# A change to a kernel

A Trainium2 kernel in raw Bass. Each change is traced through the code before it is run; then its result is given, and at the end why.

## The inputs

From the reference program:

~~~python
kernel_name = 'mk_perceiver_d4_seqx_r8_6fdcb4'
~~~

The reference program's inputs, by name, type and shape:

~~~text
x: float32 [16, 64, 128]
ctx_1024: float32 [16, 1601, 128]
mask_BxS2_bf1: bool [16, 1601]
L0_attn_w_qkv: float32 [128, 384]
L0_attn_b_qkv: float32 [384]
L0_attn_w_out: float32 [128, 128]
L0_attn_b_out: float32 [128]
L0_ffn_w_gate: float32 [352, 128]
L0_ffn_w_up: float32 [352, 128]
L0_ffn_w_down: float32 [128, 352]
L1_xattn_Wq: float32 [128, 1024]
L1_xattn_Wk: float32 [128, 1024]
L1_xattn_Wv: float32 [128, 1024]
L1_xattn_Wo: float32 [1024, 128]
L1_xattn_bo: float32 [128]
L1_attn_Wk: float32 [128, 128]
L1_attn_bk: float32 [128]
L1_attn_Wv: float32 [128, 512]
L1_attn_bv: float32 [512]
L1_attn_Wf: float32 [512, 128]
L1_attn_bf: float32 [128]
L1_ffn_gate_w: float32 [8, 128]
L1_ffn_fc1_w: float32 [8, 512, 128]
L1_ffn_fc1_b: float32 [8, 1, 512]
L1_ffn_fc2_w: float32 [8, 512, 128]
L1_ffn_fc2_b: float32 [8, 1, 128]
L2_xattn_w_q: float32 [128, 1024]
L2_xattn_w_k: float32 [128, 1024]
L2_xattn_w_v: float32 [128, 1024]
L2_xattn_w_o: float32 [1024, 128]
L2_attn_weight: float32 [2048, 128]
L2_ffn_w_router: float32 [8, 128]
L2_ffn_b_router: float32 [8]
L2_ffn_w_experts: float32 [8, 128, 128]
L2_ffn_b_experts: float32 [8, 128]
L3_xattn_Wq: float32 [128, 128]
L3_xattn_bq: float32 [128]
L3_xattn_Wk: float32 [128, 128]
L3_xattn_bk: float32 [128]
L3_xattn_Wv: float32 [128, 128]
L3_xattn_bv: float32 [128]
L3_xattn_Wo: float32 [128, 128]
L3_xattn_bo: float32 [128]
L3_attn_w_qkv: float32 [3072, 128]
L3_attn_w_out: float32 [128, 1024]
L3_attn_b_out: float32 [128]
L3_ffn_router_w: float32 [128, 8]
L3_ffn_w1: float32 [8, 128, 128]
L3_ffn_w2: float32 [8, 128, 128]
L3_ffn_shared_gate_up: float32 [128, 256]
L3_ffn_shared_down: float32 [128, 128]
L3_ffn_shared_gate_w: float32 [128, 1]
~~~

## The kernel

This version passes the check below. Parts that the changes do not touch are left out, as marked.

~~~python
from contextlib import ExitStack
import concourse.bass as bass
from concourse import mybir
ALU = mybir.AluOpType
ACT = mybir.ActivationFunctionType
F32 = mybir.dt.float32
F32R = mybir.dt.float32r
I32 = mybir.dt.int32
U8 = mybir.dt.uint8
X = mybir.AxisListType.X
ds = bass.ds
B, S, D = 16, 64, 128
NT = B * S // 128
K = 1601
# ... lines 15 to 21 left out
ONE = 1
SEMS = 72
def settle(eng):
    eng.nop(nofuse=True)
class Link:
    def __init__(self, eng, sem, base=0):
        self.eng, self.sem, self.base, self.n = eng, sem, base, 0
# ... lines 29 to 45 left out
        self.ident = self.keep("ident", [128, 128])
# ... lines 47 to 53 left out
    def sem(self, name):
        self.used += 1
        return self.pool[self.used - 1]
    def credit(self, sems):
        for sem in sems:
# ... lines 59 to 63 left out
        for sem in used:
            self.nc.gpsimd.sem_clear(sem)
        self.credit(used)
    def sb(self, st, name, shape, dt=F32):
        self.n += 1
        return st.enter_context(self.nc.sbuf_tensor(f"{name}_{self.n}", shape, dt))
    def ps(self, st, name, shape, dt=F32):
        self.n += 1
        return st.enter_context(self.nc.psum_tensor(f"{name}_{self.n}", shape, dt))
# ... lines 73 to 78 left out
    loaded, made, filled = c.sem("x_loaded"), c.sem("const_made"), c.sem("const_filled")
    with nc.Block() as block:
        @block.sync
        def _(sp):
            sp.dma_start(c.x[:], c.dram["x"].rearrange("(t b) s d -> (b s) t d", b=2)).then_inc(loaded, 16)
            sp.wait_ge(loaded, 16 + ONE)
# ... lines 85 to 105 left out
        loaded = [c.sem("nat_loaded0"), c.sem("nat_loaded1")]
        turned, copied = c.sem("ctx_turned"), c.sem("ctx_copied")
        stored = [c.sem("trn_stored0"), c.sem("trn_stored1")]
        ctx = c.dram["ctx_1024"]
        with nc.Block() as block:
            def load(sp, b, j):
                n = K // 128
                sp.dma_start(nat[:, j, 0:n, :], ctx[ds(b, 1), 0:n * 128, :].rearrange("b (c p) d -> p (b c) d", p=128)
                             ).then_inc(loaded[j], 16)
                sp.dma_start(nat[0:K - n * 128, j, n, :],
                             ctx[ds(b, 1), n * 128:K, :].rearrange("b p d -> p (b d)")).then_inc(loaded[j], 16)
# ... lines 117 to 167 left out
        loaded, filled = c.sem("loaded"), c.sem("filled")
# ... lines 169 to 181 left out
            def _(pool):
                for out, value in fills:
                    pool.memset(out, value).then_inc(filled, 1)
                if fills:
                    pool.wait_ge(filled, len(fills) + ONE)
# ... lines 187 to 225 left out
            def _(pe):
                for t in range(NT):
                    pe.wait_ge(xn_ready, t + 1 + ONE)
                    pe.transpose(pt[:, t, :], c.xn[:, t, :], c.ident[:]).then_inc(turned, 1)
# ... lines 230 to 236 left out
            def _(pe):
                for n, (out, src) in enumerate(jobs):
                    if n >= 2:
                        pe.wait_ge(copied, n - 1 + ONE)
                    p, f = src.shape
                    pe.transpose(pt[n % 2][0:f, 0:p], src, c.ident[0:p, 0:p]).then_inc(turned, 1)
            @block.vector
            def _(dve):
                for n, (out, src) in enumerate(jobs):
                    p, f = src.shape
                    dve.wait_ge(turned, n + 1 + ONE)
                    dve.tensor_copy(out, pt[n % 2][0:f, 0:p]).then_inc(copied, 1)
                dve.wait_ge(copied, len(jobs) + ONE)
# ... lines 250 to 253 left out
        summed, copied = c.sem("summed"), c.sem("sum_copied")
# ... lines 255 to 266 left out
            def _(dve):
                for n, (out, terms) in enumerate(jobs):
                    p, f = out.shape
                    dve.wait_ge(summed, n + 1 + ONE)
                    dve.tensor_copy(out, pm[n % 2][0:p, 0:f]).then_inc(copied, 1)
                dve.wait_ge(copied, len(jobs) + ONE)
def head_blocks(c, st, lhsT, rhs, out):
    nc = c.nc
    spread = c.sb(st, "spread", [128, H, D])
# ... lines 276 to 278 left out
        def _(dve):
            for h in range(H):
                dve.tensor_scalar(spread[:, h, :], rhs, c.headmask[:, h:h + 1], None, ALU.mult
                                  ).then_inc(spread_done, 1)
            dve.wait_ge(spread_done, H + ONE)
# ... lines 284 to 290 left out
        made, by_dve, by_act = c.sem("bank_made"), c.sem("bank_by_dve"), c.sem("bank_by_act")
# ... lines 292 to 380 left out
def wide_cross_attention(c, wq, wk, wv, wo, bo, scale, masked):
# ... lines 382 to 387 left out
    AHEAD = 2
# ... lines 389 to 435 left out
        psB = c.ps(st, "psB", [128, 512])
# ... lines 437 to 448 left out
        STEPS = range(-AHEAD, UNITS + 1)
# ... lines 450 to 725 left out
def topk_cross_attention(c, N, QT, WkT, bk):
# ... lines 727 to 730 left out
    HALF = (K + 1) // 2
    KP = 2 * HALF
    LOW = -3.0e38
    TOPK = 32
    LISTS = 7
    with ExitStack() as st:
# ... lines 737 to 740 left out
        SS = c.sb(st, "SS", [128, 3, KP])
# ... lines 742 to 745 left out
        top = c.sb(st, "top", [128, 2, TOPK])
# ... lines 747 to 762 left out
        loaded = [c.sem("ctx_loaded0"), c.sem("ctx_loaded1")]
        filled, kp_ready, kt_ready, stat_ready = c.sem("filled"), c.sem("kp_ready"), c.sem("kt_ready"), c.sem("stat_ready")
# ... lines 765 to 1090 left out
        bias = c.sb(st, "biases", [128, 3])
# ... lines 1092 to 1111 left out
        made, summed, done = c.sem("cols_made"), c.sem("bias_summed"), c.sem("bias_done")
# ... lines 1113 to 1123 left out
            def _(pe):
                pe.wait_ge(made, 1 + ONE)
                pe.matmul(pb[:], cols[:], w, start=True, stop=True).then_inc(summed, 1)
# ... lines 1127 to 1130 left out
        summed, done = c.sem("proj_summed"), c.sem("proj_done")
        with nc.Block() as block:
            @block.tensor
            def _(pe):
                for n in range(0, B * S, 512):
                    pe.matmul(pp[:, n:n + 512], w, src[:, n:n + 512], start=True, stop=True).then_inc(summed, 1)
# ... lines 1137 to 1149 left out
    order, flagged = c.sem("mask_order"), c.sem("flagged")
# ... lines 1151 to 1174 left out
def small_attention(c, kind, W, Wq=None, bq=None, Wk=None, bk=None, M=None, scale=1.0, bv_row=None, Wf=None):
# ... lines 1176 to 1179 left out
    with ExitStack() as st:
# ... lines 1181 to 1193 left out
        if kind == "l1":
            G, GT = lanes("G", [128, 512]), lanes("GT", [128, 4, 128])
# ... lines 1196 to 1201 left out
        order = c.sem("order")
# ... lines 1203 to 1210 left out
        if kind in ("l0", "l1"):
# ... lines 1212 to 1488 left out
        bias = c.sb(st, "bias", [128, 3])
# ... lines 1490 to 1539 left out
def route(c, st, Wr, br, weights, cap=None):
    nc = c.nc
    coef = c.sb(st, "coef", [128, NT, E])
    with ExitStack() as s:
# ... lines 1544 to 1551 left out
        ps = c.ps(s, "logits", [128, NT * E])
        pc = c.ps(s, "counts", [128, 4, NT * E])
        made, order, logits, sub, expd = (c.sem(n) for n in ("made", "order", "logits", "sub", "expd"))
        picked, counted, done = c.sem("picked"), c.sem("counted"), c.sem("done")
        with nc.Block() as block:
            @block.gpsimd
            def _(pool):
# ... lines 1559 to 1562 left out
                link(pool.affine_select(out=tri[:], in_=tri[:], compare_op=ALU.is_ge, fill=0.0, base=0,
                                        pattern=[[1, 128]], channel_multiplier=-1))
# ... lines 1565 to 1579 left out
            def _(act):
                act.wait_ge(sub, 1 + ONE)
                act.activation(p[:], p[:], ACT.Exp).then_inc(expd, 1)
# ... lines 1583 to 1628 left out
def add_expert_bias(c, coef, b):
    nc = c.nc
    with ExitStack() as st:
        cT = c.sb(st, "coefT", [E, NT, 128])
        pb = c.ps(st, "pb", [128, NT, 128])
        summed, added = c.sem("bias_summed"), c.sem("bias_added")
# ... lines 1635 to 1637 left out
            def _(pe):
                for t in range(NT):
                    last = pe.matmul(pb[:, t, :], cT[:, t, :], b, start=True, stop=True)
                last.then_inc(summed, 1)
            @block.vector
            def _(dve):
                dve.wait_ge(summed, 1 + ONE)
                dve.tensor_tensor(c.x[:], c.x[:], pb[:], ALU.add).then_inc(added, 1)
                dve.wait_ge(added, 1 + ONE)
def experts(c, coef, w1, w2, C, func, b1=None):
    nc = c.nc
    turn = b1 is not None
    with ExitStack() as st:
# ... lines 1651 to 1656 left out
        psH = c.ps(st, "psH", [128, C, 512])
        psY = c.ps(st, "psY", [128, 2, 512])
        psX = c.ps(st, "psX", [128, 512])
        loaded = [c.sem("w_loaded0"), c.sem("w_loaded1")]
        w1_turned, w1_ready, coef_ready = c.sem("w1_turned"), c.sem("w1_ready"), c.sem("coef_ready")
        h_ready, h_done, y_ready, y_used = (c.sem(n) for n in ("h_ready", "h_done", "y_ready", "y_used"))
        with nc.Block() as block:
            def load(sp, e, j):
                sp.dma_start(w1n[:, j], w1[ds(e, 1)].rearrange("e (c p) d -> p (e c) d", p=128)
                             ).then_inc(loaded[j], 16)
                sp.dma_start(w2n[:, j], w2[ds(e, 1)].rearrange("e (c p) d -> p (e c) d", p=128)
                             ).then_inc(loaded[j], 16)
# ... lines 1669 to 1709 left out
            def _(act):
                with act.Fori(0, E // 2) as i:
                    for k in range(4):
# ... lines 1713 to 1716 left out
                        for q in range(C):
                            act.wait_ge(h_ready, (i * 4 + k) * C + (q + 1) + ONE)
                            act.activation(hT[:, k % 2, q, :], psH[:, q, :], func,
                                           bias=be[:, j, q:q + 1] if turn else 0.0).then_inc(h_done, 1)
# ... lines 1721 to 1767 left out
def stage_l2_ffn(c):
    nc, d = c.nc, c.dram
    with ExitStack() as st:
# ... lines 1771 to 1781 left out
        ps = c.ps(st, "psE", [128, 2, E * D])
        made, used = c.sem("made"), c.sem("used")
# ... lines 1784 to 1803 left out
def stage_l3_ffn(c):
    nc, d = c.nc, c.dram
    with ExitStack() as st:
# ... lines 1807 to 1821 left out
        made, gated, ready, summed, done = (c.sem(n) for n in ("made", "gated", "ready", "summed", "done"))
# ... lines 1823 to 1836 left out
            def _(act):
                act.wait_ge(made, 1 + ONE)
                act.activation(gate[:], psG[:], ACT.Silu).then_inc(gated, 1)
                act.activation(sg[:], psg[:], ACT.Sigmoid).then_inc(gated, 1)
# ... lines 1841 to 1856 left out
    link(dve.scalar_tensor_tensor(out=a, in0=v, scalar=-1.0, in1=v, op0=ALU.mult, op1=ALU.max))
    link(dve.tensor_scalar(q, a, 5.0, 2.0, ALU.is_gt, ALU.mult))
    for mid in (3.5, 2.5):
        link(dve.scalar_tensor_tensor(out=q, in0=a, scalar=mid, in1=q, op0=ALU.is_gt, op1=ALU.add))
    link(dve.tensor_scalar(q, q, 2.0, None, ALU.mult))
    for mid in (1.75, 1.25, 0.75, 0.25):
        link(dve.scalar_tensor_tensor(out=q, in0=a, scalar=mid, in1=q, op0=ALU.is_gt, op1=ALU.add))
# ... lines 1864 to 1866 left out
def stage_l0_ffn(c):
    nc, d = c.nc, c.dram
    I = 352
    IC = [(0, 128), (128, 128), (256, 96)]
    with ExitStack() as st:
# ... lines 1872 to 1886 left out
        def quantize_all(parts):
            order = c.sem("quant_order")
            with nc.Block() as block:
                @block.vector
                def _(dve):
                    link = Link(dve, order)
                    for v in parts:
                        p, n = v.shape[0], v.shape[1]
                        quantize(dve, link, v, a[0:p, 0:n, :], q[0:p, 0:n, :], s[0:p, 0:n, :], r[0:p, 0:n, :])
# ... lines 1896 to 1900 left out
        with ExitStack() as s2:
            pg = c.ps(s2, "pg", [128, 2, 512])
            pu = c.ps(s2, "pu", [128, 2, 512])
            made, silu, used = c.sem("made"), c.sem("silu"), c.sem("used")
            with nc.Block() as block:
                @block.tensor
                def _(pe):
                    for t in range(NT):
# ... lines 1909 to 1911 left out
                        pe.matmul(pu[:, t % 2, 0:I], xqT[:, t, :], wT[:, 1, :], start=True, stop=True
                                  ).then_inc(made, 1)
                @block.scalar
                def _(act):
                    for t in range(NT):
                        act.wait_ge(made, t + 1 + ONE)
                        act.activation(u[:, t, :], pg[:, t % 2, 0:I], ACT.Silu).then_inc(silu, 1)
                @block.vector
                def _(dve):
                    for t in range(NT):
                        dve.wait_ge(silu, t + 1 + ONE)
                        dve.tensor_tensor(h[:, t, :], u[:, t, :], pu[:, t % 2, 0:I], ALU.mult).then_inc(used, 1)
                    dve.wait_ge(used, NT + ONE)
        quantize_all([h[:].rearrange("p t (n b) -> p (t n) b", b=16)])
        turn_all(c, [(hT[0:n, k, t, :], h[:, t, o:o + n]) for k, (o, n) in enumerate(IC) for t in range(NT)])
        py = c.ps(st, "py", [128, NT, D])
        summed, added = c.sem("summed"), c.sem("added")
        with nc.Block() as block:
            @block.tensor
            def _(pe):
                for t in range(NT):
                    for k, (o, n) in enumerate(IC):
                        last = pe.matmul(py[:, t, :], hT[0:n, k, t, :], wdT[0:n, k, :], start=(k == 0), stop=(k == 2))
                last.then_inc(summed, 1)
            @block.vector
            def _(dve):
                dve.wait_ge(summed, 1 + ONE)
                dve.tensor_tensor(c.x[:], c.x[:], py[:], ALU.add).then_inc(added, 1)
                dve.wait_ge(added, 1 + ONE)
BIG = 1.0e30
def stage_l0_xattn(c):
# ... lines 1943 to 1962 stand in the diff
    with ExitStack() as st:
        ctxT = c.sb(st, "ctxT", [128, 2, 2, K])
        ctxsq = c.sb(st, "ctxsq", [128, 2, 2, K])
        xm2 = c.sb(st, "xm2", [128, 2, 128])
        dsq = c.sb(st, "dsq", [128, 2, K])
        dd = c.sb(st, "dd", [128, 2, K])
        sq = c.sb(st, "sq", [128, NT, D])
        bb = c.sb(st, "bb", [128, NT])
# ... lines 1971 to 1974 left out
        loaded = [[c.sem(f"loaded{u}{j}") for j in range(2)] for u in range(2)]
        order, xm2_ready = c.sem("order"), c.sem("xm2")
        sq_ready, made, clamped = signals("sq"), signals("made"), signals("clamped")
        rooted, stored = signals("rooted"), signals("stored")
        with nc.Block() as block:
            def load(sp, p, u):
                for j in range(2):
                    sp.dma_start(ctxT[:, u, j, :], c.ctxT[ds(p * 2 + j, 1)].rearrange("b p k -> p (b k)")
                                 ).then_inc(loaded[u][j], 16)
            @block.sync
            def _(sp):
                load(sp, 0, 0)
                load(sp, 1, 1)
                with sp.Fori(0, NT // 2 - 1) as i:
                    for u in range(2):
                        sp.wait_ge(made[u], i + 1 + ONE)
                        settle(sp)
                        load(sp, i * 2 + (2 + u), u)
            @block.gpsimd
            def _(pool):
                with pool.Fori(0, NT // 2) as i:
                    for u in range(2):
                        pool.wait_ge(made[u], i + ONE)
# ... lines 1998 to 2018 left out
            def _(dve):
                def tokens(p, u):
                    dve.tensor_scalar(xm2[:, u, :], c.xnT[:, ds(p * 128, 128)], -2.0, None, ALU.mult
                                      ).then_inc(xm2_ready, 1)
                def pairs(i, final):
                    link = Link(dve, order, i * 2 + 2)
                    for u in range(2):
                        link(dve.tensor_copy(bcur[:, u:u + 1], bb[:, ds(i * 2 + u, 1)]))
                        dve.wait_ge(rooted[u], i + ONE)
                        dve.wait_ge(made[u], i + 1 + ONE)
# ... lines 2029 to 2036 left out
                link = Link(dve, order)
                link(dve.tensor_tensor(sq[:], c.xn[:], c.xn[:], ALU.mult))
                link(dve.reduce_sum(bb[:], sq[:], axis=X))
# ... lines 2040 to 2043 left out
            def _(act):
                with act.Fori(0, NT // 2) as i:
                    for u in range(2):
                        act.wait_ge(clamped[u], i + 1 + ONE)
                        act.wait_ge(stored[u], i * 16 + ONE)
                        act.activation(dd[:, u, :], dsq[:, u, :], ACT.Sqrt).then_inc(rooted[u], 1)
                        act.wait_ge(rooted[u], i + 1 + ONE)
                        act.dma_start(dist[ds(i * 2 + u, 1)].rearrange("t p k -> p (t k)"), dd[:, u, :]
                                      ).then_inc(stored[u], 16)
                for u in range(2):
                    act.wait_ge(stored[u], 16 * (NT // 2) + ONE)
BLOCKS = 128 // B
ROWS = (K + BLOCKS - 1) // BLOCKS
FROM = [(r * ROWS, min(ROWS, K - r * ROWS)) for r in range(BLOCKS)]
CG = 16
def by_block(pool, link, tile, values):
    link(pool.memset(tile, values[-1]))
# ... lines 2061 to 2337 stand in the diff
    HALF = B * S // 2
    with ExitStack() as st:
        hi = c.sb(st, "hi", [128, B * S])
        lo = c.sb(st, "lo", [128, B * S])
        tmp = c.sb(st, "tmp", [128, HALF])
        row1 = c.sb(st, "row1", [128, len(KC)])
        inside = c.sb(st, "inside", [128, len(KC), B * S])
        ctxN = c.sb(st, "ctxN", [128, RING, len(KC), D])
        sumT = c.sb(st, "sumT", [128, B * S])
        psA = c.ps(st, "psA", [128, 2, 512])
        psX = c.ps(st, "psX", [128, NT, 128])
        ends, made, order = c.sem("ends"), c.sem("made"), c.sem("order")
        loaded = [c.sem(f"loaded{j}") for j in range(RING)]
        summed, copied, turned, done = (c.sem(n) for n in ("summed", "copied", "turned", "done"))
        with nc.Block() as block:
            def load(sp, b, j):
                n = K // 128
                sp.dma_start(ctxN[:, j, 0:n, :], c.dram["ctx_1024"][ds(b, 1), 0:n * 128, :].rearrange(
                    "b (c p) d -> p (b c) d", p=128)).then_inc(loaded[j], 16)
                sp.dma_start(ctxN[0:K - n * 128, j, n, :], c.dram["ctx_1024"][ds(b, 1), n * 128:K, :].rearrange(
                    "b p d -> p (b d)")).then_inc(loaded[j], 16)
            @block.sync
            def _(sp):
                sp.dma_start(hi[:], row_bcast(hi_dram)).then_inc(ends, 16)
                sp.dma_start(lo[:], row_bcast(lo_dram)).then_inc(ends, 16)
                for j in range(RING):
                    load(sp, j, j)
                with sp.Fori(0, B // RING - 1) as i:
                    for j in range(RING):
                        sp.wait_ge(summed, i * RING + (j + 1) + ONE)
                        settle(sp)
                        load(sp, i * RING + (RING + j), j)
            @block.gpsimd
            def _(pool):
                pool.iota(row1[:], pattern=[[128, len(KC)]], base=1, channel_multiplier=1,
                          allow_small_or_imprecise_dtypes=True).then_inc(made, 1)
            @block.vector
            def _(dve):
                link = Link(dve, order)
                dve.wait_ge(made, 1 + ONE)
# ... lines 2378 to 2385 left out
            def _(act):
                with act.Fori(0, NT) as i:
                    for j in range(2):
                        act.wait_ge(summed, i * 2 + (j + 1) + ONE)
                        act.activation(sumT[:, ds(i * 128 + j * S, S)], psA[:, j, 0:S], ACT.Copy).then_inc(copied, 1)
            @block.vector
            def _(dve):
                dve.wait_ge(turned, 1 + ONE)
                dve.tensor_tensor(c.x[:], c.x[:], psX[:], ALU.add).then_inc(done, 1)
                dve.wait_ge(done, 1 + ONE)
# ... lines 2396 to 2415 left out
def perceiver(nc, dram, out):
    with ExitStack() as ctx:
# ... lines 2418 to 2424 left out
        stored = c.sem("out_stored")
        with nc.Block() as block:
            @block.sync
            def _(sp):
                sp.dma_start(out.rearrange("(t b) s d -> (b s) t d", b=2), c.x[:]).then_inc(stored, 16)
                sp.wait_ge(stored, 16 + ONE)
# ... lines 2431 to 2446 left out
~~~

## The check

Each version is built for the chip and then run in the instruction-level simulator with its race detector on. The run must end, and the outputs must be finite and agree with the reference within bounds. A version can fail by a data race, a semaphore race, a deadlock, NaN or inf, wrong values, a read of memory that it has not written, or a refusal by the build. The simulator fills memory that was never written with NaN and refuses most reads of bytes that still belong to an earlier tile.

## Change 1, to the kernel above

~~~diff
--- before.py
+++ after.py
@@ -1943,20 +1943,12 @@
     nc = c.nc
     layernorm(c)
     dist = nc.dram_tensor("dist_scratch", [NT, 128, K], F32, kind="Internal").ap()
-    cost = nc.dram_tensor("cost_scratch", [B, S + 1, K], F32, kind="Internal").ap()
-    step = nc.dram_tensor("step_scratch", [B, S, K], F32, kind="Internal").ap()
     hi_dram = nc.dram_tensor("hi_scratch", [B * S], F32, kind="Internal").ap()
     lo_dram = nc.dram_tensor("lo_scratch", [B * S], F32, kind="Internal").ap()
     distances(c, dist)
     c.end_stage()
-    accumulate_costs(c, dist.rearrange("t (b s) k -> (t b) s k", b=2), cost)
-    with ExitStack() as st:
-        iota1 = c.sb(st, "iota1", [128, K])
-        stays = c.sb(st, "stays", [128, NT, K])
-        choose_steps(c, cost, step, iota1, stays)
-        c.end_stage()
-        trace_back(c, step, iota1, hi_dram)
-        look_up_lows(c, iota1, stays, hi_dram, lo_dram)
+    align(c, dist.rearrange("t (b s) k -> (t b) s k", b=2), hi_dram, lo_dram)
+    c.end_stage()
     add_aligned(c, hi_dram, lo_dram)
 def distances(c, dist):
     nc = c.nc
@@ -2061,277 +2053,250 @@
     for r in range(BLOCKS - 1, 0, -1):
         link(pool.affine_select(out=tile, in_=tile, compare_op=ALU.is_ge, fill=values[r - 1], base=-r * B,
                                 pattern=[[0, 1]], channel_multiplier=1))
-def accumulate_costs(c, dist, cost):
+def align(c, dist, hi_dram, lo_dram):
     nc = c.nc
     STEPS = S + BLOCKS - 1
+    G = 4
+    NB = (STEPS + G - 1) // G
+    LAG = 2 * G
+    DIAGONAL = 0.75
+    MAGIC = 12582912.0
     with ExitStack() as st:
-        dcol = c.sb(st, "dcol", [128, STEPS, ROWS + 1])
-        rcol = c.sb(st, "rcol", [128, STEPS + 1, ROWS + 1])
-        m = c.sb(st, "m", [128, ROWS + 1])
-        next_block = c.sb(st, "next_block", [128, 128])
-        top = c.sb(st, "top", [128, 1])
-        big = c.sb(st, "big", [B, K])
-        psB = c.ps(st, "psB", [128, 1])
-        loaded = [c.sem(f"loaded{g}") for g in range(S // CG)]
-        order, filled, stored, pool_order = (c.sem(n) for n in ("order", "filled", "stored", "pool_order"))
-        scanned, moved = c.sem("scanned"), c.sem("moved")
-        with nc.Block() as block:
-            @block.vector
-            def _(dve):
-                dve.memset(dcol[:, 0:STEPS // 2, :], 0.0).then_inc(filled, 1)
-                dve.memset(rcol[:, 0, :], BIG).then_inc(filled, 1)
-                dve.memset(big[:], BIG).then_inc(filled, 1)
-                dve.memset(next_block[:, 0:B], 0.0).then_inc(filled, 1)
-                dve.tensor_copy(next_block[:, B:128], c.ident[:, 0:128 - B]).then_inc(filled, 1)
-                dve.wait_ge(filled, 5 + ONE)
-                dve.memset(rcol[0:B, 0, 0:1], 0.0).then_inc(filled, 1)
-                dve.wait_ge(filled, 6 + ONE)
-            @block.gpsimd
-            def _(pool):
-                link = Link(pool, pool_order)
-                link(pool.memset(dcol[:, STEPS // 2:STEPS, :], 0.0))
-                by_block(pool, link, top[:], [BIG] + [0.0] * (BLOCKS - 1))
-        with nc.Block() as block:
-            def load(eng, g, r):
-                o, w = FROM[r]
-                eng.dma_start(dcol[r * B:r * B + B, g * CG + r:g * CG + r + CG, 1:1 + w],
-                              dist[:, g * CG:g * CG + CG, o:o + w]).then_inc(loaded[g], 16)
-            def store(eng, g, r):
-                o, w = FROM[r]
-                eng.dma_start(cost[:, 1 + g * CG:1 + g * CG + CG, o:o + w],
-                              rcol[r * B:r * B + B, 1 + g * CG + r:1 + g * CG + r + CG, 1:1 + w]).then_inc(stored, 16)
-            @block.sync
-            def _(sp):
-                for g in range(S // CG):
-                    for r in range(0, BLOCKS, 2):
-                        load(sp, g, r)
-                sp.dma_start(cost[:, 0, :], big[:]).then_inc(stored, 16)
-                for g in range(S // CG):
-                    for r in range(0, BLOCKS, 2):
-                        sp.wait_ge(scanned, (g + 1) * CG + r + ONE)
-                        store(sp, g, r)
-                sp.wait_ge(stored, 16 * (1 + BLOCKS * S // CG) + ONE)
-            @block.scalar
-            def _(act):
-                for g in range(S // CG):
-                    for r in range(1, BLOCKS, 2):
-                        load(act, g, r)
-                for g in range(S // CG):
-                    for r in range(1, BLOCKS, 2):
-                        act.wait_ge(scanned, (g + 1) * CG + r + ONE)
-                        store(act, g, r)
-            @block.tensor
-            def _(pe):
-                for s in range(STEPS):
-                    pe.wait_ge(scanned, s + ONE)
-                    pe.matmul(psB[:], next_block[:],
-                              rcol[:, ds(s, 1), ROWS:ROWS + 1].rearrange("p a k -> p (a k)"),
-                              start=True, stop=True).then_inc(moved, 1)
-            @block.vector
-            def _(dve):
-                def step(s):
-                    link = Link(dve, order, s * 2)
-                    before = rcol[:, ds(s, 1), :].rearrange("p a k -> p (a k)")
-                    link(dve.tensor_tensor(m[:, 1:ROWS + 1], before[:, 0:ROWS], before[:, 1:ROWS + 1], ALU.min))
-                    dve.wait_ge(moved, s + 1 + ONE)
-                    link(dve.tensor_tensor(m[:, 0:1], psB[:], top[:], ALU.add))
-                    dve.tensor_tensor_scan(rcol[:, ds(s + 1, 1), :].rearrange("p a k -> p (a k)"), m[:],
-                                           dcol[:, ds(s, 1), :].rearrange("p a k -> p (a k)"), BIG,
-                                           ALU.min, ALU.add).then_inc(scanned, 1)
-                    dve.wait_ge(scanned, s + 1 + ONE)
-                for g in range(S // CG):
-                    dve.wait_ge(loaded[g], 16 * BLOCKS + ONE)
-                    for s in range(g * CG, g * CG + CG):
-                        step(s)
-                for s in range(S, STEPS):
-                    step(s)
-def choose_steps(c, cost, step, iota1, stays):
-    nc = c.nc
-    with ExitStack() as st:
-        cur = c.sb(st, "cur", [128, 2, K + 1])
-        left = c.sb(st, "left", [128, 2, K + 1])
-        best = c.sb(st, "best", [128, K])
-        slope = c.sb(st, "slope", [128, 2, K])
-        back = c.sb(st, "back", [128, 2, K])
-        stay = c.sb(st, "stay", [128, K])
-        drift = c.sb(st, "drift", [128, 2, K])
-        loaded = [c.sem("loaded0"), c.sem("loaded1")]
-        stored = [c.sem("stored0"), c.sem("stored1")]
-        made, filled, sloped = c.sem("iota_made"), c.sem("filled"), c.sem("sloped")
-        best_ready, back_ready, stay_ready = c.sem("best_ready"), c.sem("back_ready"), c.sem("stay_ready")
-        stays_ready, drift_ready = c.sem("stays_ready"), c.sem("drift_ready")
+        col = c.sb(st, "col", [128, S, ROWS])
+        iota_far = c.sb(st, "iota_far", [128, ROWS])
+        same_batch = c.sb(st, "same_batch", [128, BLOCKS, B])
+        place = c.sb(st, "place", [128, S + 1])
+        with ExitStack() as s2:
+            dcol = c.sb(s2, "dcol", [128, STEPS, ROWS + 1])
+            rows = c.sb(s2, "rows", [128, 2, G + 1, ROWS + 1])
+            m = c.sb(s2, "m", [128, 2, G, ROWS + 1])
+            stay = c.sb(s2, "stay", [128, 2, G, ROWS + 1])
+            slant = c.sb(s2, "slant", [128, G, ROWS + 1])
+            moves = c.sb(s2, "moves", [128, 2, G, ROWS + 1])
+            next_block = c.sb(s2, "next_block", [128, 128])
+            top = c.sb(s2, "top", [128, 1])
+            ps_cost = [c.ps(s2, f"ps_cost{j}", [128, 1]) for j in range(2)]
+            ps_drift = [c.ps(s2, f"ps_drift{j}", [128, 1]) for j in range(2)]
+            loaded = [c.sem(f"loaded{g}") for g in range(S // CG)]
+            filled, pool_order, spread = c.sem("filled"), c.sem("pool_order"), c.sem("batches_spread")
+            scanned, cost_moved, edge_ready = c.sem("scanned"), c.sem("cost_moved"), c.sem("edge_ready")
+            least, row_carried = c.sem("least"), c.sem("row_carried")
+            stay_ready, slant_ready, moves_ready = c.sem("stay_ready"), c.sem("slant_ready"), c.sem("moves_ready")
+            drifted, drift_moved, drift_edge = c.sem("drifted"), c.sem("drift_moved"), c.sem("drift_edge")
+            unskewed = c.sem("unskewed")
+            with nc.Block() as block:
+                @block.vector
+                def _(dve):
+                    dve.memset(dcol[:, 0:STEPS // 2, :], 0.0).then_inc(filled, 1)
+                    dve.memset(rows[:, 0, 0, :], BIG).then_inc(filled, 1)
+                    dve.memset(stay[:, :, :, 0:1], 0.0).then_inc(filled, 1)
+                    dve.memset(next_block[:, 0:B], 0.0).then_inc(filled, 1)
+                    dve.tensor_copy(next_block[:, B:128], c.ident[:, 0:128 - B]).then_inc(filled, 1)
+                    dve.wait_ge(filled, 5 + ONE)
+                    dve.memset(rows[0:B, 0, 0, 0:1], 0.0).then_inc(filled, 1)
+                    dve.memset(col[96:128, :, FROM[-1][1]:ROWS], 0.0).then_inc(filled, 1)
+                    blocks = c.ident[:].rearrange("p (r b) -> p b r", b=B)
+                    dve.reduce_sum(same_batch[:, 0, :], blocks, axis=X).then_inc(spread, 1)
+                    dve.wait_ge(spread, 1 + ONE)
+                    for r in range(1, BLOCKS):
+                        dve.tensor_copy(same_batch[:, r, :], same_batch[:, 0, :]).then_inc(spread, 1)
+                    dve.wait_ge(spread, BLOCKS + ONE)
+                    dve.wait_ge(filled, 7 + ONE)
+                @block.gpsimd
+                def _(pool):
+                    link = Link(pool, pool_order)
+                    link(pool.memset(dcol[:, STEPS // 2:STEPS, :], 0.0))
+                    link(pool.iota(iota_far[:], pattern=[[1, ROWS]], base=1, channel_multiplier=0,
+                                   allow_small_or_imprecise_dtypes=True))
+                    link(pool.tensor_scalar(iota_far[:], iota_far[:], MAGIC, None, ALU.add))
+                    by_block(pool, link, top[:], [BIG] + [0.0] * (BLOCKS - 1))
+                    by_block(pool, link, place[:, S:S + 1], [MAGIC + K - r * ROWS for r in range(BLOCKS)])
+            with nc.Block() as block:
+                def load(eng, g, r):
+                    o, w = FROM[r]
+                    eng.dma_start(dcol[r * B:r * B + B, g * CG + r:g * CG + r + CG, 1:1 + w],
+                                  dist[:, g * CG:g * CG + CG, o:o + w]).then_inc(loaded[g], 16)
+                def rows_of(k):
+                    return min(G, STEPS - k * G)
+                def batch(s):
+                    return s // G % 2, s % G
+                @block.sync
+                def _(sp):
+                    for g in range(S // CG):
+                        for r in range(0, BLOCKS, 2):
+                            load(sp, g, r)
+                    for g in range(S // CG):
+                        for r in range(BLOCKS):
+                            o, w = FROM[r]
+                            sp.wait_ge(drifted, g * CG + r + CG + ONE)
+                            sp.dma_start(col[r * B:r * B + B, g * CG:g * CG + CG, 0:w],
+                                         dcol[r * B:r * B + B, g * CG + r:g * CG + r + CG, 1:1 + w]
+                                         ).then_inc(unskewed, 16)
+                    sp.wait_ge(unskewed, 16 * BLOCKS * S // CG + ONE)
+                @block.tensor
+                def _(pe):
+                    def move_cost(s):
+                        j, n = batch(s)
+                        pe.wait_ge(scanned, s + ONE)
+                        if s >= 2:
+                            pe.wait_ge(edge_ready, s - 1 + ONE)
+                        pe.matmul(ps_cost[s % 2][:], next_block[:], rows[:, j, n, ROWS:ROWS + 1],
+                                  start=True, stop=True).then_inc(cost_moved, 1)
+                    def move_drift(s):
+                        pe.wait_ge(drifted, s + ONE)
+                        if s >= 3:
+                            pe.wait_ge(drift_edge, s - 1 + ONE)
+                        pe.matmul(ps_drift[s % 2][:], next_block[:], dcol[:, s - 1, ROWS:ROWS + 1],
+                                  start=True, stop=True).then_inc(drift_moved, 1)
+                    for s in range(STEPS + LAG):
+                        if s < STEPS:
+                            if s % G == 0 and s:
+                                pe.wait_ge(row_carried, s // G + ONE)
+                            move_cost(s)
+                        if s - LAG >= 1:
+                            move_drift(s - LAG)
+                @block.scalar
+                def _(act):
+                    for g in range(S // CG):
+                        for r in range(1, BLOCKS, 2):
+                            load(act, g, r)
+                    def set_edge(s):
+                        j, n = batch(s)
+                        act.wait_ge(cost_moved, s + 1 + ONE)
+                        if s >= 2 * G:
+                            act.wait_ge(stay_ready, s // G - 1 + ONE)
+                        act.activation(m[:, j, n, 0:1], ps_cost[s % 2][:], ACT.Identity, bias=top[:]
+                                       ).then_inc(edge_ready, 1)
+                    def carry_row(k):
+                        act.wait_ge(scanned, k * G + ONE)
+                        if k >= 2:
+                            act.wait_ge(slant_ready, k - 1 + ONE)
+                        act.activation(rows[:, k % 2, 0, :], rows[:, 1 - k % 2, G, :], ACT.Copy).then_inc(row_carried, 1)
+                    def set_drift_edge(s):
+                        j, n = batch(s)
+                        if s == 0:
+                            act.wait_ge(moves_ready, 1 + ONE)
+                            act.activation(moves[:, 0, 0, 0:1], top[:], ACT.Copy, scale=0.0).then_inc(drift_edge, 1)
+                        else:
+                            act.wait_ge(drift_moved, s + ONE)
+                            act.wait_ge(moves_ready, s // G + 1 + ONE)
+                            act.activation(moves[:, j, n, 0:1], ps_drift[s % 2][:], ACT.Copy).then_inc(drift_edge, 1)
+                    for s in range(STEPS + LAG):
+                        if s < STEPS:
+                            if s % G == 0 and s:
+                                carry_row(s // G)
+                            set_edge(s)
+                        if s >= LAG:
+                            set_drift_edge(s - LAG)
+                @block.vector
+                def _(dve):
+                    def nearer(s):
+                        j, n = batch(s)
+                        dve.wait_ge(scanned, s + ONE)
+                        if s % G == 0 and s:
+                            dve.wait_ge(row_carried, s // G + ONE)
+                        if s >= 2 * G:
+                            dve.wait_ge(stay_ready, s // G - 1 + ONE)
+                        dve.tensor_tensor(m[:, j, n, 1:ROWS + 1], rows[:, j, n, 0:ROWS], rows[:, j, n, 1:ROWS + 1],
+                                          ALU.min).then_inc(least, 1)
+                    def scan_cost(s):
+                        j, n = batch(s)
+                        dve.wait_ge(least, s + 1 + ONE)
+                        dve.wait_ge(edge_ready, s + 1 + ONE)
+                        if s % CG == 0 and s < S:
+                            dve.wait_ge(loaded[s // CG], 16 * BLOCKS + ONE)
+                        dve.tensor_tensor_scan(rows[:, j, n + 1, :], m[:, j, n, :], dcol[:, s, :], BIG,
+                                               ALU.min, ALU.add).then_inc(scanned, 1)
+                    def find_stays(k):
+                        j, w = k % 2, rows_of(k)
+                        dve.wait_ge(scanned, k * G + w + ONE)
+                        if k >= 2:
+                            dve.wait_ge(drifted, (k - 1) * G + ONE)
+                        dve.tensor_tensor(stay[:, j, 0:w, 1:ROWS + 1], rows[:, j, 1:w + 1, 0:ROWS],
+                                          m[:, j, 0:w, 1:ROWS + 1], ALU.is_lt).then_inc(stay_ready, 1)
+                    def find_slants(k):
+                        j, w = k % 2, rows_of(k)
+                        if k:
+                            dve.wait_ge(moves_ready, k + ONE)
+                        dve.tensor_tensor(slant[:, 0:w, 1:ROWS + 1], rows[:, j, 0:w, 0:ROWS], rows[:, j, 0:w, 1:ROWS + 1],
+                                          ALU.is_le).then_inc(slant_ready, 1)
+                    def find_moves(k):
+                        j, w = k % 2, rows_of(k)
+                        dve.wait_ge(stay_ready, k + 1 + ONE)
+                        dve.wait_ge(slant_ready, k + 1 + ONE)
+                        dve.scalar_tensor_tensor(out=moves[:, j, 0:w, 1:ROWS + 1], in0=slant[:, 0:w, 1:ROWS + 1],
+                                                 scalar=DIAGONAL, in1=stay[:, j, 0:w, 1:ROWS + 1], op0=ALU.mult,
+                                                 op1=ALU.max).then_inc(moves_ready, 1)
+                    def scan_drift(s):
+                        j, n = batch(s)
+                        dve.wait_ge(drift_edge, s + 1 + ONE)
+                        dve.wait_ge(moves_ready, s // G + 1 + ONE)
+                        dve.wait_ge(scanned, s + 1 + ONE)
+                        dve.tensor_tensor_scan(dcol[:, s, :], stay[:, j, n, :], moves[:, j, n, :], 0.0,
+                                               ALU.mult, ALU.add).then_inc(drifted, 1)
+                    for s in range(NB * G + LAG):
+                        if s < STEPS:
+                            nearer(s)
+                        k, part = s // G - 1, s % G
+                        if 0 <= k < NB:
+                            if part == 0:
+                                find_stays(k)
+                            elif part == 1:
+                                find_slants(k)
+                            elif part == 2:
+                                find_moves(k)
+                        if 0 <= s - LAG < STEPS:
+                            scan_drift(s - LAG)
+                        if s < STEPS:
+                            scan_cost(s)
+                    dve.wait_ge(drifted, STEPS + ONE)
+        junk = c.sb(st, "junk", [128, ROWS])
+        part = c.sb(st, "part", [128, 1])
+        taken = c.sb(st, "taken", [128, S])
+        hi = c.sb(st, "hi", [128, S])
+        lo = c.sb(st, "lo", [128, S])
+        ps_taken = [c.ps(st, f"ps_taken{j}", [128, 1]) for j in range(4)]
+        found, summed, placed, kept = c.sem("found"), c.sem("summed"), c.sem("placed"), c.sem("kept")
+        order, stored = c.sem("order"), c.sem("ends_stored")
         with nc.Block() as block:
             @block.sync
             def _(sp):
-                def load(t):
-                    j = t % 2
-                    if t >= 2:
-                        sp.wait_ge(sloped, t - 1 + ONE)
-                        sp.wait_ge(back_ready, t - 1 + ONE)
-                    for b in range(2):
-                        r = slice(b * S, b * S + S)
-                        sp.dma_start(cur[r, j, 1:K + 1], cost[t * 2 + b, 1:S + 1, :]).then_inc(loaded[j], 16)
-                        sp.dma_start(left[r, j, 1:K + 1], cost[t * 2 + b, 0:S, :]).then_inc(loaded[j], 16)
-                for t in range(NT):
-                    load(t)
-            @block.gpsimd
-            def _(pool):
-                pool.iota(iota1[:], pattern=[[1, K]], base=1, channel_multiplier=0,
-                          allow_small_or_imprecise_dtypes=True).then_inc(made, 1)
-                pool.wait_ge(filled, 2 + ONE)
-                for t in range(NT):
-                    j = t % 2
-                    pool.wait_ge(loaded[j], 64 * (t // 2 + 1) + ONE)
-                    if t >= 2:
-                        pool.wait_ge(stay_ready, t - 1 + ONE)
-                    pool.tensor_tensor(slope[:, j, :], cur[:, j, 0:K], left[:, j, 0:K], ALU.subtract
-                                       ).then_inc(sloped, 1)
-            @block.vector
-            def _(dve):
-                def nearest(t):
-                    j = t % 2
-                    dve.wait_ge(loaded[j], 64 * (t // 2 + 1) + ONE)
-                    if t:
-                        dve.wait_ge(back_ready, t + ONE)
-                    dve.tensor_tensor(best[:], cur[:, j, 0:K], left[:, j, 0:K], ALU.min).then_inc(best_ready, 1)
-                def go_back(t):
-                    j = t % 2
-                    dve.wait_ge(best_ready, t + 1 + ONE)
-                    if t >= 2:
-                        dve.wait_ge(drift_ready, t - 1 + ONE)
-                    dve.tensor_tensor(back[:, j, :], best[:], left[:, j, 1:K + 1], ALU.is_le).then_inc(back_ready, 1)
-                def go_on(t):
-                    j = t % 2
-                    dve.wait_ge(back_ready, t + 1 + ONE)
-                    dve.wait_ge(sloped, t + 1 + ONE)
-                    if t:
-                        dve.wait_ge(drift_ready, t + ONE)
-                    dve.scalar_tensor_tensor(out=stay[:], in0=slope[:, j, :], scalar=0.0, in1=back[:, j, :],
-                                             op0=ALU.is_lt, op1=ALU.mult).then_inc(stay_ready, 1)
-                def count_stays(t):
-                    dve.wait_ge(stay_ready, t + 1 + ONE)
-                    dve.tensor_tensor_scan(stays[:, t, :], stay[:], stay[:], 0.0, ALU.mult, ALU.add
-                                           ).then_inc(stays_ready, 1)
-                def count_drift(t):
-                    j = t % 2
-                    if t >= 2:
-                        dve.wait_ge(stored[j], 16 * (t // 2) + ONE)
-                    dve.tensor_tensor_scan(drift[:, j, :], stay[:], back[:, j, :], 0.0, ALU.mult, ALU.add
-                                           ).then_inc(drift_ready, 1)
-                dve.memset(cur[:, :, 0:1], BIG).then_inc(filled, 1)
-                dve.memset(left[:, :, 0:1], BIG).then_inc(filled, 1)
-                dve.wait_ge(filled, 2 + ONE)
-                nearest(0)
-                go_back(0)
-                for t in range(NT):
-                    go_on(t)
-                    if t + 1 < NT:
-                        nearest(t + 1)
-                    count_stays(t)
-                    if t + 1 < NT:
-                        go_back(t + 1)
-                    count_drift(t)
-                dve.wait_ge(stays_ready, NT + ONE)
-                dve.wait_ge(made, 1 + ONE)
-            @block.scalar
-            def _(act):
-                for t in range(NT):
-                    act.wait_ge(drift_ready, t + 1 + ONE)
-                    act.dma_start(step[2 * t:2 * t + 2].rearrange("b s k -> (b s) k"), drift[:, t % 2, :]
-                                  ).then_inc(stored[t % 2], 16)
-                for j in range(2):
-                    act.wait_ge(stored[j], 16 * (NT // 2) + ONE)
-def trace_back(c, step, iota1, hi_dram):
-    nc = c.nc
-    with ExitStack() as st:
-        col = c.sb(st, "col", [128, S, ROWS])
-        junk = c.sb(st, "junk", [128, ROWS])
-        part = c.sb(st, "part", [128, 1])
-        same_batch = c.sb(st, "same_batch", [128, BLOCKS, B])
-        before = c.sb(st, "before", [128, 1])
-        hi = c.sb(st, "hi", [128, S + 1])
-        psH = c.ps(st, "psH", [128, 1])
-        loaded = [c.sem(f"loaded{g}") for g in range(S // CG)]
-        found, summed, set_, stored = c.sem("found"), c.sem("summed"), c.sem("hi_set"), c.sem("hi_stored")
-        filled, pool_order = c.sem("filled"), c.sem("pool_order")
-        with nc.Block() as block:
-            @block.gpsimd
-            def _(pool):
-                link = Link(pool, pool_order)
-                by_block(pool, link, before[:], [float(-r * ROWS) for r in range(BLOCKS)])
-            @block.vector
-            def _(dve):
-                dve.memset(col[96:128, :, FROM[-1][1]:ROWS], 0.0).then_inc(filled, 1)
-                blocks = c.ident[:].rearrange("p (r b) -> p b r", b=B)
-                dve.reduce_sum(same_batch[:, 0, :], blocks, axis=X).then_inc(filled, 1)
-                dve.wait_ge(filled, 2 + ONE)
-                for r in range(1, BLOCKS):
-                    dve.tensor_copy(same_batch[:, r, :], same_batch[:, 0, :]).then_inc(filled, 1)
-                dve.wait_ge(filled, 1 + BLOCKS + ONE)
-        with nc.Block() as block:
-            def load(eng, g, r):
-                o, w = FROM[r]
-                eng.dma_start(col[r * B:r * B + B, g * CG:g * CG + CG, 0:w],
-                              step[:, g * CG:g * CG + CG, o:o + w]).then_inc(loaded[g], 16)
-            @block.sync
-            def _(sp):
-                for g in reversed(range(S // CG)):
-                    for r in range(0, BLOCKS, 2):
-                        load(sp, g, r)
-                sp.wait_ge(set_, S + 1 + ONE)
-                sp.dma_start(hi_dram.rearrange("(b s) -> b s", b=B), hi[0:B, 1:S + 1]).then_inc(stored, 16)
-                sp.wait_ge(stored, 16 + ONE)
-            @block.scalar
-            def _(act):
-                for g in reversed(range(S // CG)):
-                    for r in range(1, BLOCKS, 2):
-                        load(act, g, r)
+                sp.wait_ge(order, 4 + ONE)
+                sp.dma_start(hi_dram.rearrange("(b s) -> b s", b=B), hi[0:B, :]).then_inc(stored, 16)
+                sp.dma_start(lo_dram.rearrange("(b s) -> b s", b=B), lo[0:B, :]).then_inc(stored, 16)
+                sp.wait_ge(stored, 32 + ONE)
             @block.tensor
             def _(pe):
                 for n in range(S):
                     pe.wait_ge(found, n + 1 + ONE)
-                    pe.matmul(psH[:], same_batch[:].rearrange("p r b -> p (r b)"), part[:],
+                    if n >= 4:
+                        pe.wait_ge(kept, n - 3 + ONE)
+                    pe.matmul(ps_taken[n % 4][:], same_batch[:].rearrange("p r b -> p (r b)"), part[:],
                               start=True, stop=True).then_inc(summed, 1)
+            @block.scalar
+            def _(act):
+                for n in range(S):
+                    act.wait_ge(placed, n + 1 + ONE)
+                    act.activation(taken[:, S - 1 - n:S - n], ps_taken[n % 4][:], ACT.Copy).then_inc(kept, 1)
             @block.vector
             def _(dve):
-                dve.tensor_scalar(hi[:, S:S + 1], before[:], float(K), None, ALU.add).then_inc(set_, 1)
-                dve.wait_ge(set_, 1 + ONE)
-                for g in range(S // CG):
-                    dve.wait_ge(loaded[S // CG - 1 - g], 16 * BLOCKS + ONE)
-                    for n in range(g * CG, g * CG + CG):
-                        place = n * -1 + S
-                        dve.scalar_tensor_tensor(out=junk[:], in0=iota1[:, 0:ROWS], scalar=hi[:, ds(place, 1)],
-                                                 in1=col[:, ds(place - 1, 1), :].rearrange("p a k -> p (a k)"),
-                                                 op0=ALU.is_equal, op1=ALU.mult, accum_out=part[:]
-                                                 ).then_inc(found, 1)
-                        dve.wait_ge(summed, n + 1 + ONE)
-                        dve.tensor_tensor(hi[:, ds(place - 1, 1)], hi[:, ds(place, 1)], psH[:], ALU.subtract
-                                          ).then_inc(set_, 1)
-                        dve.wait_ge(set_, n + 2 + ONE)
-def look_up_lows(c, iota1, stays, hi_dram, lo_dram):
-    nc = c.nc
-    with ExitStack() as st:
-        hi = c.sb(st, "hi", [128, NT])
-        lo = c.sb(st, "lo", [128, NT])
-        junk = c.sb(st, "junk", [128, K])
-        loaded, order, stored = c.sem("loaded"), c.sem("order"), c.sem("stored")
-        with nc.Block() as block:
-            @block.sync
-            def _(sp):
-                with nc.allow_non_contiguous_dma(reason="1024 single numbers"):
-                    sp.dma_start(hi[:], hi_dram.rearrange("(t p) -> p t", p=128)).then_inc(loaded, 16)
-                    sp.wait_ge(order, NT + 1 + ONE)
-                    sp.dma_start(lo_dram.rearrange("(t p) -> p t", p=128), lo[:]).then_inc(stored, 16)
-                    sp.wait_ge(stored, 16 + ONE)
-            @block.vector
-            def _(dve):
+                for n in range(S):
+                    at = S - n
+                    if n:
+                        dve.wait_ge(placed, n + ONE)
+                    dve.scalar_tensor_tensor(out=junk[:], in0=iota_far[:], scalar=place[:, at:at + 1],
+                                             in1=col[:, at - 1, :], op0=ALU.is_equal, op1=ALU.mult,
+                                             accum_out=part[:]).then_inc(found, 1)
+                    dve.wait_ge(summed, n + 1 + ONE)
+                    dve.tensor_tensor(place[:, at - 1:at], place[:, at:at + 1], ps_taken[n % 4][:], ALU.subtract
+                                      ).then_inc(placed, 1)
+                dve.wait_ge(placed, S + ONE)
+                dve.wait_ge(kept, S + ONE)
                 link = Link(dve, order)
-                dve.wait_ge(loaded, 16 + ONE)
-                for t in range(NT):
-                    link(dve.scalar_tensor_tensor(out=junk[:], in0=iota1[:], scalar=hi[:, t:t + 1],
-                                                  in1=stays[:, t, :], op0=ALU.is_equal, op1=ALU.mult,
-                                                  accum_out=lo[:, t:t + 1]))
-                link(dve.tensor_tensor(lo[:], hi[:], lo[:], ALU.subtract))
+                link(dve.tensor_scalar(hi[:], place[:, 1:S + 1], -MAGIC, None, ALU.add))
+                link(dve.tensor_scalar(lo[:], taken[:], -DIAGONAL / 2, None, ALU.add))
+                link(dve.tensor_tensor(lo[:], place[:, 1:S + 1], lo[:], ALU.subtract))
+                link(dve.tensor_scalar(lo[:], lo[:], -MAGIC, None, ALU.add))
 def add_aligned(c, hi_dram, lo_dram):
     nc = c.nc
     RING = 4
~~~

### Trace

1. Hunks.
- Hunk 1: drops the DRAM scratches `cost` and `step` and four calls; calls `align`, then `c.end_stage()`.
- Hunk 2, fill block: new SBUF `col`, `iota_far`, `same_batch`, `place`, `dcol`, `rows`, `m`, `stay`, `slant`, `moves`; PSUM `ps_cost[2]`, `ps_drift[2]`.
- Hunk 2, main block: cost scan and drift scan in batches of G=4, LAG=8; drift overwrites `dcol`, and a DMA copies it to `col`.
- Hunk 2, trace block: `place`, `taken`, `ps_taken[4]`, `hi`, `lo`, two stores on `stored`.

2. Sizes. BLOCKS=8, ROWS=201, STEPS=71, NB=18, last width 194. In bytes per partition: `col` 51456, `dcol` 57368, `rows` 8080, `m`, `stay`, `moves` 6464 each, `slant` 3232, about 141 KB. The old `choose_steps` held 9 rows of K beside `stays` and 9 more, about 115 KB. Resident buffers are left out, so no total can be formed. `align` takes 24 semaphores plus those of `add_aligned`'s stage being separate, below SEMS=72.

3. First writes. `rows[:,0,0,:]` is set to BIG; `rows[:,1,0,:]` comes from `carry_row(1)`. `stay` column 0 is zeroed for both slots. `slant` column 0 is never read. `moves` column 0 is written by `set_drift_edge` before each scan. `col[96:128,:,194:201]` is zeroed in the first block; the DMA for r=6 then overwrites its part. `filled` counts 7, `spread` 8, both matching the waits. `order` receives 4 links; `Link`'s body is left out.

4. Ring `rows`, row 0. `carry_row(k)` waits `scanned>=4k` for row 4 of the other slot. It overwrites row 0 of batch k-2, read by `find_slants(k-2)` (`slant_ready>=k-1`, waited), by `nearer` and `move_cost` of step 4(k-2), both upstream of `scanned>=4k`. PE and DVE readers wait `row_carried`. Closed.

5. Does ACT's read of row 4 precede the rewrite? `carry_row(k)` reads slot 1-k%2 row 4, rewritten by `scan_cost(4(k+1)+3)`. `nearer(4k)` already waited `row_carried>=k` on DVE. PE's reads of rows 1..3 precede `edge_ready`, which `scan_cost` waits on.

6. Rows 1..4, DVE readers against DVE rewrites. For batch 0: `find_stays(0)` at s=4, `find_slants(0)` at s=5, `find_moves(0)` at s=6 waits `stay_ready>=1` and `slant_ready>=1`. The first rewrite is `scan_cost(8)`, after those waits. `find_slants(k)` has no `scanned` wait of its own, but `find_stays(k)` one step earlier waited `scanned>=4k+w`, and `nearer(4k)` waited `row_carried`. Ordered.

7. Ring `m`. `set_edge(8)` and `nearer(8)` wait `stay_ready>=1`. The other reader, `scan_cost(0)`, is covered for DVE by `scanned>=8` and for ACT through `cost_moved>=9`, whose matmul waited `scanned>=8`. `find_stays` reads `m` columns 1.. written by `nearer`, upstream of `scanned`.

8. Rings `stay`, `moves`, `slant`. `find_stays(2)` at s=12 waits `drifted>=4`; `scan_drift(3)` was issued at s=11, so the wait can be met. The slot's readers are drift scans 0..3 and `find_moves(0)`, on which `scan_drift(0)` waited. `find_moves(2)` rewrites `moves` slot 0 after that same wait. ACT's `set_drift_edge(8)` waits `moves_ready>=3`, hence after scans 0..3. `find_slants(k)` waits `moves_ready>=k` before reusing `slant`. For k=17, w=3: `scanned>=71` at s=72, `drifted>=64` with scan 63 issued at s=71. Both reachable.

9. PSUM. `move_cost(s)` waits `edge_ready>=s-1`, the ACT read of step s-2 on that bank. `move_drift(s)` waits `drift_edge>=s-1`; `drift_edge` counts from s=0, so this is `set_drift_edge(s-2)`. First uses are s=1 and s=2, on different tiles. For `ps_taken`, ACT reads after `placed>=n+1`, so after DVE's read; PE reuses at n+4 after `kept>=n+1`. The bank placement of separate PSUM tensors is decided in the builder and is not printed. DVE's next read is of another tile.

10. Deadlock question, iteration s=8. DVE: `nearer(8)` needs `carry_row(2)`, which needs `scanned>=8` and `slant_ready>=1`, both earlier. `scan_drift(0)` needs `set_drift_edge(0)`, behind `set_edge(8)` on ACT, which needs `move_cost(8)`, needing only `scanned>=8`, `row_carried>=2`, `edge_ready>=7`. Iteration 9: `move_drift(1)` needs `drifted>=1` from iteration 8. `set_drift_edge(4)` at iteration 12 needs `find_moves(1)` from s=10. PE and ACT loop to 78, giving drift 70; DVE matches. No cycle.

11. `dcol`. `scan_drift(s)` waits `scanned>=s+1`. Row s for block r lies in group (s-r)//16, at most s//16, waited at `scan_cost(16g)` with the full 128. The unskew DMA for (g,r) reads rows up to 16g+r+15 after `drifted>=16g+r+16`; the last needs 71. `unskewed` ends at 16*8*64//16=512 for 32 DMAs. `stored` is waited at the full 32.

12. Costs across blocks. Column 0 at step s holds the previous block's last value, min(edge, BIG)+0. Start-up rows have zero distance; could the 0 at `rows[0:B,0,0,0]` spread? After step 0 block 0 holds real costs; block 1 first gets a real edge at step 1, its column 0. Before that it holds BIG, as in the removed code.

13. Decision rule. Old: back = min(cur,diag) <= left; stay = back and cur<diag. New: stay = cur < min(diag,left); otherwise slant = diag<=left. They differ only when cur==left<diag exactly: old stays, new gives moves=max(0,0)=0. Float distance sums make such ties rare among real cells. A BIG tie needs diag>BIG, which does not occur. The reference's tie order is not printed.

14. Encoding. drift = stay*state+moves: a run of n stays ending in a diagonal gives n+0.75, ending in left gives n. A run starting at k=0 has edge 0? For block 0, `next_block[:,0:B]`=0 gives edge 0; at k=0 cur is column 0 = BIG, so stay is 0. `place` lies near 1.5*2^23 with spacing 1, so subtracting n+0.75 rounds to n+1, the old drift. lo: taken-0.375 is n+0.375 or n-0.375, both rounding to n, the old stay count. The edge passes through an fp32 matmul and Copy; fractions of 0.75 leave a margin of 0.125 or more.

15. `place` per block starts at MAGIC+K-201r; fill values up to 12584513 are exact in fp32. `iota_far` is MAGIC+1..201. Only the owning block matches; for block 7 values above 194 never occur. `hi[0:B]` is block 0, offset 0. `taken[:,S-1-n]` pairs with `place[:,S-n]`, which is index S-1-n of `place[:,1:S+1]`. Consistent.

16. `part`: rewritten at n+1 after `summed>=n+1` waited in step n. `junk` and `hi`/`lo` reuse freed `s2` space only after the block ends. Operands: GpSimd touches SBUF only; each DVE op has at most one PSUM input; the memset starts at partition 96. `Copy` with `scale=0.0` on BIG gives 0, finite. `Identity` with bias tile `top` reads bytes filled in the first block. The Trainium skill does not say more on these forms.

17. Weighing. No certain fault emerged. Possible ones, in order: a build objection to an activation form or to space, a bank shared by neighbouring PSUM tensors, a tie difference. The riskiest new access is `find_moves(k)` and `set_drift_edge` rewriting `moves`, closed by `dve.wait_ge(drifted, (k - 1) * G + ONE)` and `moves_ready>=s//G+1`. The forecast is a pass.

Verdict before the run: it passes the check (chance of passing: 72 in 100).

### Result

The version passed the check. It also gave the right result on a Trainium2 chip.

## Why change 1 passed

A near version failed with a data race:

~~~text
PsumBankConflict: PSUM bank conflict (core 0): Activation READ(ps_taken0_43) and the earlier DVE READ(ps_taken0_43) both use PSUM bank 0, partitions 0-31, and nothing orders them: the earlier instruction is DVE instruction #400 and engine Activation is only synchronized with DVE instructions through #399.
Prior Instruction I-3219 : DVE TensorTensor wait:S[stage_sem_b_20]>=2 out=[dt.float32@place_25_set+63:[[65, 128], [1, 1]]] in=[dt.float32@place_25_set+64:[[65, 128], [1, 1]], dt.float32@ps_taken0_43_set:[[1, 128], [1, 1]]] op=AluOpType.subtract  update:S[stage_sem_b_21]++1
[cut]
~~~

From that version to this one:

~~~diff
--- before.py
+++ after.py
@@ -2277,5 +2277,5 @@
             def _(act):
                 for n in range(S):
-                    act.wait_ge(summed, n + 1 + ONE)
+                    act.wait_ge(placed, n + 1 + ONE)
                     act.activation(taken[:, S - 1 - n:S - n], ps_taken[n % 4][:], ACT.Copy).then_inc(kept, 1)
             @block.vector
~~~

The tightest place is the trace block, where two engines read the same PSUM tile `ps_taken[n % 4]`: DVE in `dve.tensor_tensor(place[:, at - 1:at], place[:, at:at + 1], ps_taken[n % 4][:], ALU.subtract)` and ACT in the `Copy` into `taken`. The Trainium skill, "PSUM — Partial Sum Buffer", states that two engines on one bank and quadrant at once collide, reads against reads included, and that colliding readers mostly get wrong data.

The line that keeps it right is `act.wait_ge(placed, n + 1 + ONE)`. `placed` is incremented by the DVE subtract itself, so ACT reads only after DVE's read has completed. PE reuses the tile at n+4 behind `pe.wait_ge(kept, n - 3 + ONE)`, which follows both reads.

The near version waited on `summed` instead, the count DVE also waits on, so both readers were released by the same matmul. Its message names that pair: an Activation read of `ps_taken0_43` against I-3219, the subtract writing `place` offset 63 from offset 64, which is n=0. ACT was synchronized only through DVE #399, likely via `found` and the matmul; the subtract is #400. Message and skill page agree. The removed `psH` had DVE as its only reader. That near version on the chip: not run.

The trace in hindsight. Step 9 decided it: "ACT reads after `placed>=n+1`, so after DVE's read", with PE held by `kept`. It did not state that two reads of one bank collide.

Step 2's "about 141 KB" stands: the listed buffers sum to 139,528 bytes, the smaller tiles add 2,092, giving 141,620. Its "24 semaphores" is false: `align` takes 25, 19 for the fill and main blocks and 6 for the trace block, still below 72. Its figures for the old `choose_steps` are false too: that function held 12 rows of K beside the 9 of `iota1` and `stays`, 21 rows or about 134 KB, not 115 KB.

Neither miscount changes the forecast.

Steps 2, 3, 9, 13 and 16 rested on unprinted matter: resident buffers, `Link`'s body, bank placement, the reference's tie order, the end of a block. The result settles the space, activation-form and shared-bank doubts; the tie difference only for these inputs.

To carry over. When a change gives a PSUM tile a second reading engine on the same bank and quadrant, check that something orders the two reads, as here one reader waiting on the other's completion semaphore. Both waiting on the producing matmul leaves two reads of one bank unordered.
